# A change to a kernel

A Trainium2 kernel in raw Bass. Each change is traced through the code before it is run; then its result is given, and at the end why.

## The inputs

From the reference program:

~~~python
kernel_name = 'mk_gnn_resnorm_d2_gnn_r8_0d7f06'
~~~

The reference program's inputs, by name, type and shape:

~~~text
x: float32 [12500, 128]
src: int32 [212500]
dst: int32 [212500]
edge_attr_128: float32 [212500, 128]
L0_gnn_WQ: float32 [128, 128]
L0_gnn_WK: float32 [128, 128]
L0_gnn_WV: float32 [128, 128]
L0_gnn_WE: float32 [128, 128]
L0_gnn_bn_gamma: float32 [128]
L0_gnn_bn_beta: float32 [128]
L1_gnn_W: float32 [128, 128]
L1_gnn_att_src: float32 [128]
L1_gnn_att_dst: float32 [128]
L1_gnn_bias_gat: float32 [128]
L1_gnn_W1: float32 [128, 128]
L1_gnn_b1: float32 [128]
L1_gnn_g1: float32 [128]
L1_gnn_be1: float32 [128]
L1_gnn_W2: float32 [128, 128]
L1_gnn_b2: float32 [128]
L1_gnn_g2: float32 [128]
L1_gnn_be2: float32 [128]
~~~

## The kernel

This version passes the check below. Parts that the changes do not touch are left out, as marked.

~~~python
from contextlib import ExitStack
import concourse.bass as bass
from concourse import mybir
F32 = mybir.dt.float32
I32 = mybir.dt.int32
ALU = mybir.AluOpType
ACT = mybir.ActivationFunctionType
AX = mybir.AxisListType.X
P = 128
D = 128
H = 8
DH = D // H
N = 12500
E = 212500
G = 512
NG = -(-N // G)
NP = NG * G
T = G // P
NB = NP // P
CE = 512
K = CE // P
U, V = 8, 16
B = 8
STAGES = 3
NC = -(-(-(-E // CE)) // V) * V
CR = 104
CJ = NC // CR
W = 64
SG = N // NG
ROW1 = 132
LAST = E - (NC - 1) * CE
# ... lines 32 to 39 left out
LEAD = 2
# ... lines 41 to 44 left out
SLOPE = 0.2
# ... lines 46 to 50 left out
    def __init__(self, eng, sem, start=0):
        self.eng, self.sem, self.start, self.n = eng, sem, start, 0
# ... lines 53 to 58 left out
def lead(eng, sems, by):
    for sem in sems:
        eng.sem_inc(sem, by)
# ... lines 62 to 69 left out
def over_groups_ahead(eng, body, slots=2):
# ... lines 71 to 77 left out
def over_chunks(eng, body, last, slots):
    turns = last // slots - 1
    with eng.Fori(0, turns) as turn:
        for u in range(slots):
            body(turn * slots + u, u, False)
    for c in range(turns * slots, last):
        body(c, c % slots, True)
# ... lines 85 to 99 left out
    base = eng.value_load(m["base_row"][0:1, bass.ds(c, 1)], min_val=0, max_val=N - 1)
    return nc.s_assert_within(base + j * W, 0, N - 1, skip_runtime_bounds_check_because="j*64 is at most the chunk's "
                              "largest destination less base[c]")
def base_registers(eng, ctx, n, name):
    return [ctx.enter_context(eng.register(name=f"{name}{i}")) for i in range(n)]
def load_bases(eng, m, regs, c):
    eng.load(regs, m["base_row"][0:1, bass.ds(c, len(regs))])
def known_base(nc, eng, reg):
    return nc.s_assert_within(eng.snap(reg), 0, N - 1, skip_runtime_bounds_check_because="a chunk's base is one of its destinations")
def at(i, n):
    return bass.ds(i * n, n)
# ... lines 111 to 115 left out
def landed(i, slot, each, slots):
    return before(i, slot, each, slots) + each
def build(nc, xt, xk, src_cols, dst_rows, dst_cols, edges, weights, vectors, out):
    with ExitStack() as ctx:
        def sb(name, shape, dt=F32):
            return ctx.enter_context(nc.sbuf_tensor(name, shape, dt))
# ... lines 122 to 136 left out
        m["acc"] = sb("acc", [P, 2, NP])
        m["dst_local"] = sb("dst_local", [P, NC, K])
# ... lines 139 to 141 left out
        m["ident"] = sb("ident", [P, P])
# ... lines 143 to 150 left out
        m["third"] = sb("third", [P, NP])
        m["raw"] = sb("raw", [P, 4, K, W])
        m["pw"] = sb("pw", [P, 2, K, W])
        m["off"] = sb("off", [P, K, W])
# ... lines 155 to 164 left out
        sem = lambda name: counted(nc, ctx, m, name)
        sb = lambda name, shape, dt=F32: ctx.enter_context(nc.sbuf_tensor(name, shape, dt))
        ps = lambda name, shape: ctx.enter_context(nc.psum_tensor(name, shape, F32))
        acc = m["acc"]
# ... lines 169 to 198 left out
        sums_out, turned = sem("sums_out"), sem("spread_and_turned")
        gated, scored = sem("gated"), sem("scored")
        weighed, valued, summed, added = sem("weighed"), sem("valued"), sem("summed"), sem("added")
        mult, clear = sem("mult"), sem("cleared")
# ... lines 203 to 216 left out
        ps_sum = ps("ps_sum", [P, 2, CE // 2])
        ps_turn = ps("ps_turn", [P, 2, CE])
        ps_iota = ps("ps_iota", [P, CE])[:, 0:W]
        regs = ctx.enter_context(ExitStack())
# ... lines 221 to 230 left out
            def load_window(u, j):
                base = known_base(nc, sp, bases[j])
                sp.dma_start(qw[:, u % 4], m["q_table"][bass.ds(base, W), :]).then_inc(window_in[u % 4], 16)
# ... lines 234 to 266 left out
            def body(c, v, peeled):
                if v == 0:
                    load_bases(sp, m, bases[0:V - 4] if peeled else bases, c + 4)
                sp.wait_ge(turned, c + 1)
                if not (peeled and c + 4 >= NC):
                    load_local(c + 4, v)
                    load_edges(c + 4, v)
                    load_window(v, v)
                if v % B == 5 and not (peeled and c + 11 >= NC):
                    sp.wait_ge(kv_in[7], landed(c, v % U, 16 * K, U))
                    load_src((c - v) * K + (v // B + 2) * (B * K), v // B)
# ... lines 278 to 294 left out
            def gather(c, v, last=False):
                u, i = v % U, v // B
                if u == 0:
                    pool.wait_ge(src_in[i], landed(c, v, 16, V))
                alone(pool, m["passed"])
                for k in range(-(-LAST // P) if last else K):
                    nc.gpsimd.indirect_dma_start(
                        out=kv[:, u, k, 0:2 * D], out_offset=None, in_=m["kv_table"],
                        in_offset=bass.IndirectOffsetOnAxis(ap=idx[:, i, u * K + k:u * K + k + 1],
                                                            axis=0)).then_inc(kv_in[u], 16)
# ... lines 305 to 308 left out
            def body(c, v, peeled):
                pool.wait_ge(summed, c + 1 + LEAD)
                gather(c + U, (v + U) % V, peeled and c + U == NC - 1)
# ... lines 312 to 349 left out
            def sum_up(c, u):
                b = u % 2
                pe.wait_ge(hot_ready, c + 1)
                pe.wait_ge(valued, c + 1)
                pe.wait_ge(sums_out, c - 1 + LEAD)
                for k in range(K):
                    mm = nc.tensor.matmul(ps_sum[0:W, b, 0:D + H], hot[:, u % 4, k], kv[:, u, k, D:ROW0],
                                          start=(k == 0), stop=(k == K - 1))
                mm.then_inc(summed, 1)
# ... lines 359 to 362 left out
                nc.tensor.matmul(ps_turn[:, b, 0:W], sums[:, b, 0:D], m["ident"][0:W, 0:W], start=True, stop=True)
                nc.tensor.matmul(ps_turn[0:H, b, W:2 * W], sums[:, b, D:D + H], m["ident"][0:W, 0:W],
                                 start=True, stop=True).then_inc(turned, 1)
            spread_out(0, 0, True)
            spread_out(1, 1, True)
            def body(c, u, peeled):
                sum_up(c, u)
                if not (peeled and c + 2 >= NC):
                    spread_out(c + 2, (u + 2) % U)
                turn_sums(c, u)
# ... lines 373 to 398 left out
            def weigh(c, u):
                act.wait_ge(scored, c + 1)
                nc.scalar.activation(kv[:, u, :, 2 * D:ROW0], score[:, u % 2].rearrange("p (k h) -> p k h", h=H),
                                     ACT.Exp).then_inc(weighed, 1)
            weigh(0, 0)
            def body(c, u, peeled):
                keep_sums(c, u)
                if not (peeled and c + 1 >= NC):
                    weigh(c + 1, (u + 1) % U)
# ... lines 408 to 424 left out
            do(nc.vector.tensor_copy(m["dst_local"][:], cols_i))
# ... lines 426 to 428 left out
            do(nc.vector.tensor_tensor(m["dst_local"][:], m["dst_local"][:],
                                       base_all[:].unsqueeze(2).to_broadcast([P, NC, K]), ALU.subtract))
# ... lines 431 to 468 left out
            def add_up(c, u):
                b = u % 2
                window = acc[:, 0:2, bass.ds(known_base(nc, dve, bases[u]), W)]
                dve.wait_ge(turned, c + 1 + LEAD)
                dve.wait_ge(added, c + LEAD)
                nc.vector.tensor_tensor(window, window, ps_turn[:, b, 0:2 * W].rearrange("p (a w) -> p a w", w=W),
                                        ALU.add).then_inc(added, 1)
# ... lines 476 to 485 left out
            def body(c, u, peeled):
                if u == 0:
                    load_bases(dve, m, bases, c)
                if not (peeled and c + 1 >= NC):
                    attend(c + 1, (u + 1) % U)
                if not (peeled and c + 3 >= NC):
                    one_hot(c + 3, (u + 3) % U)
                    one_hot_turned(c + 3, (u + 3) % U)
                if not (peeled and c + 1 >= NC):
                    value(c + 1, (u + 1) % U)
                add_up(c, u)
# ... lines 497 to 499 left out
        sem = lambda name: counted(nc, ctx, m, name)
        sb = lambda name, shape, dt=F32: ctx.enter_context(nc.sbuf_tensor(name, shape, dt))
        ps = lambda name, shape: ctx.enter_context(nc.psum_tensor(name, shape, F32))
        src_in, edge_in, kv_in = sem("far0_src_in"), sem("far0_edge_in"), sem("far0_kv_in")
        hot_ready, turned, copied = sem("far0_hot_ready"), sem("far0_turned"), sem("far0_copied")
        spread, scored, weighed = sem("far0_spread"), sem("far0_scored"), sem("far0_weighed")
        valued, summed, added, step = sem("far0_valued"), sem("far0_summed"), sem("far0_added"), sem("far0_step")
# ... lines 507 to 515 left out
        ps_eh, ps_q, ps_sum = ps("far0_ps_eh", [P, K, D]), ps("far0_ps_q", [P, K, D]), ps("far0_ps_sum", [P, CE])
# ... lines 517 to 519 left out
            def body(c, j, visit):
                sp.dma_start(idx[:], src_cols[:, at(c, K)]).then_inc(src_in, 16)
                base = window_base(nc, sp, m, c, j)
                sp.dma_start(qw[:], m["q_table"][bass.ds(base, W), :]).then_inc(edge_in, 16)
                sp.dma_start(eat[:], edges[bass.ds(c, 1)].rearrange("a d e -> d (a e)")).then_inc(edge_in, 16)
                sp.wait_ge(added, visit * 2)
# ... lines 526 to 528 left out
            def body(c, j, visit):
                pool.wait_ge(src_in, visit * 16)
                alone(pool, m["passed"])
                for k in range(K):
                    nc.gpsimd.indirect_dma_start(
                        out=kv[:, k], out_offset=None, in_=m["kv_table"],
                        in_offset=bass.IndirectOffsetOnAxis(ap=idx[:, k:k + 1], axis=0)).then_inc(kv_in, 16)
# ... lines 536 to 543 left out
                    mm = nc.tensor.transpose(ps_hott[0:W, at(k, P)], hot[:, k], m["ident"][:])
# ... lines 545 to 562 left out
            def body(c, j, visit):
                act.wait_ge(turned, visit)
                nc.scalar.copy(hott[:], ps_hott[0:W, :]).then_inc(copied, 1)
                act.wait_ge(scored, visit)
                nc.scalar.activation(pex[:].rearrange("p k h -> p (k h)"), score[:], ACT.Exp).then_inc(weighed, 1)
# ... lines 568 to 575 left out
                nc.vector.tensor_tensor(hot[:], m["dst_local"][:, bass.ds(c, 1), :].rearrange("p a k -> p (a k)")
                                        .unsqueeze(2).to_broadcast([P, K, W]),
                                        nodes[:].unsqueeze(1).to_broadcast([P, K, W]),
                                        ALU.is_equal).then_inc(hot_ready, 1)
# ... lines 580 to 602 left out
        last = nc.vector.bn_stats(stats[:, k], y[:, k])
# ... lines 604 to 606 left out
        last = nc.vector.bn_aggr(mv[:, k], stats[:, k])
# ... lines 608 to 611 left out
def nodes0(nc, m, xt):
    with ExitStack() as ctx:
        done_with, m["used"] = m["used"], []
        sem = lambda name: counted(nc, ctx, m, name)
        sb = lambda name, shape, dt=F32: ctx.enter_context(nc.sbuf_tensor(name, shape, dt))
        ps = lambda name, shape: ctx.enter_context(nc.psum_tensor(name, shape, F32))
# ... lines 618 to 628 left out
        acc, third, vec, w = m["acc"], m["third"], m["vec"], m["w"]
        rate, both = m["rate"], m["both"]
        inv = sb("inv", [P, NB * H])
        stats = sb("bn_slices", [P, NG, 6])
        mv, scale, shift = sb("bn_mv", [P, 2]), sb("bn_scale", [P, 1]), sb("bn_shift", [P, 1])
# ... lines 634 to 681 left out
        def _(pe):
            nc.tensor.matmul(ps_wide[:, 0, 0:D], w[:, W1G], m["ident"][:], start=True, stop=True).then_inc(wt_turned, 1)
            def turn_den(piece):
                first, end = DEN_PIECES[piece]
                for i in range((end - first) * T):
                    mm = nc.tensor.matmul(ps_rows[:, piece, at(i, H)], acc[0:H, 1, at(first * T + i, P)],
                                          m["ident"][0:H, 0:H], start=True, stop=True)
                mm.then_inc(den_turned, 1)
            def spread_inv(g):
# ... lines 691 to 693 left out
                for k in range(T):
                    mm = nc.tensor.matmul(ps_wide[:, g % 2, at(k, P)], y[:, g % 4, at(k, P)], m["ident"][:], start=True, stop=True)
# ... lines 696 to 712 left out
            def variance(g):
# ... lines 714 to 716 left out
                for k in range(T):
                    mm = nc.tensor.matmul(ps_small[:, g % 2, k:k + 1], sq[:, g % 2, at(k, P)], over_d[:], start=True, stop=True)
                mm.then_inc(var_made, 1)
            def multiply(g):
# ... lines 721 to 723 left out
                for k in range(T):
                    mm = nc.tensor.matmul(ps_xl[:, g % 2 * T + k, 0:ROW1], third[:, at(g * T + k, P)], waug[:],
# ... lines 726 to 739 left out
        def _(act):
            act.wait_ge(wt_turned, 1)
            nc.scalar.copy(w1gt[:], ps_wide[:, 0, 0:D]).then_inc(wt_copied, 1)
            for g in range(NG):
# ... lines 744 to 748 left out
                nc.scalar.copy(y[:, g % 4].rearrange("p (b d) -> p b d", d=DH),
                               inv[:, at(g, T * H)].unsqueeze(2).to_broadcast([P, T * H, DH])).then_inc(inv_wide, 1)
            act.wait_ge(ct_ready, 1)
            for g in range(NG):
# ... lines 753 to 755 left out
                nc.scalar.activation(sq[:, g % 2], ps_wide[:, g % 2], ACT.Square, bias=ct[:]).then_inc(sq_ready, 1)
                nc.scalar.activation(third[:, at(g, G)], ps_wide[:, g % 2], ACT.Identity, bias=ct[:]).then_inc(yc_ready, 1)
        @block.vector
        def _(dve):
            do = Steps(dve, h_step).ordered
            nc.vector.memset(over_d[:], 1.0 / D).then_inc(prepared, 1)
            nc.vector.tensor_scalar(centre_w[:], m["ident"][:], 1.0 / D, None, ALU.subtract).then_inc(prepared, 1)
# ... lines 763 to 769 left out
            def divide(g):
                part = acc[:, 0, at(g, G)]
                dve.wait_ge(inv_spread, g + 1)
                nc.vector.tensor_tensor(part, part, ps_wide[:, g % 2], ALU.mult).then_inc(divided, 1)
            def slice_stats(g):
                dve.wait_ge(h_ready, g + 1)
                nc.vector.bn_stats(stats[:, g], acc[:, 0, at(g, SG)]).then_inc(counted_slices, 1)
# ... lines 777 to 791 left out
            nc.vector.tensor_scalar(mv[:, 1:2], mv[:, 1:2], NORM_EPS, None, ALU.add).then_inc(bn_var, 1)
            dve.wait_ge(bn_dev, 1)
            nc.vector.tensor_tensor(scale[:], dev[:], vec[:, GAMMA0:GAMMA0 + 1], ALU.mult).then_inc(scale_ready, 1)
            dve.wait_ge(scale_ready, 1)
            def add_x(g):
                if g >= 4:
                    dve.wait_ge(centred, g - 3)
                nc.vector.scalar_tensor_tensor(y[:, g % 4], acc[:, 0, at(g, G)], scale[:], third[:, at(g, G)], ALU.mult,
                                               ALU.add).then_inc(y_ready, 1)
            def add_eps(g):
# ... lines 802 to 804 left out
                nc.vector.tensor_scalar(lvar[:, g % 2], ps_small[:, g % 2, 0:T], NORM_EPS, None, ALU.add).then_inc(ln_var, 1)
            def scale_rows(g):
# ... lines 807 to 811 left out
                nc.vector.tensor_tensor(xl[:, g % 4], ps_xl[:, at(g % 2, T), 0:ROW1],
                                        rate[:, at(g, T)].unsqueeze(2).to_broadcast([P, T, ROW1]), ALU.mult).then_inc(scaled, 1)
            do(nc.vector.tensor_tensor(shift[:], mv[:, 0:1], scale[:], ALU.mult))
            nc.vector.tensor_tensor(shift[:], vec[:, BETA0:BETA0 + 1], shift[:], ALU.subtract).then_inc(shift_ready, 1)
# ... lines 816 to 823 left out
                    add_x(g + 3)
                if g >= 1:
                    scale_rows(g - 1)
            scale_rows(NG - 1)
def edges1(nc, m, src_cols):
    with ExitStack() as ctx:
        sem = lambda name: ctx.enter_context(nc.semaphore(name))
# ... lines 831 to 842 stand in the diff
        self_step, self_ready, self_spread, self_kept = sem("self_step"), sem("self_ready"), sem("self_spread"), sem("self_kept")
        rate_spread, x1_ready, row_turned, row_kept = sem("rate_spread"), sem("x1_ready"), sem("row_turned"), sem("row_kept")
# ... lines 845 to 864 stand in the diff
        acc, third = m["acc"], m["third"]
        rate, both, self_logit = m["rate"], m["both"], m["self_logit"]
        x1t = acc[:, 1].rearrange("p (g n) -> p g n", n=G)
        ad = off.rearrange("p k w -> p (k w)")[0:NB, 0:P]
        @block.sync
        def _(sp):
# ... lines 871 to 902 stand in the diff
        def _(pool):
            def gather(c, u, last=False):
                if u % B == 0:
                    pool.wait_ge(src_in[u // B], landed(c, u, 16, V))
                alone(pool, m["passed"])
                for k in range(-(-LAST // P) if last else K):
                    nc.gpsimd.indirect_dma_start(
                        out=xg[:, u, k], out_offset=None, in_=m["xl_table"],
                        in_offset=bass.IndirectOffsetOnAxis(ap=idx[:, u // B, u % B * K + k:u % B * K + k + 1],
# ... lines 912 to 924 stand in the diff
                    pe.wait_ge(x1_ready, g - 1)
                for k in range(T):
                    mm = nc.tensor.matmul(ps_lg[:, g % 2, at(k, P)], rate[:, g * T + k:g * T + k + 1].to_broadcast([P, P]),
                                          m["ident"][:], start=True, stop=True)
                mm.then_inc(rate_spread, 1)
            def spread_self(g):
                pe.wait_ge(self_ready, 1)
                if g >= 2:
                    pe.wait_ge(self_kept, g - 1)
                for k in range(T):
                    mm = nc.tensor.matmul(ps_lg[:, 2 + g % 2, at(k, P)],
                                          self_logit[:, g * T + k:g * T + k + 1].to_broadcast([P, P]),
                                          m["ident"][:], start=True, stop=True)
                mm.then_inc(self_spread, 1)
            def turn_row(g):
# ... lines 940 to 942 left out
                if g >= 2:
                    pe.wait_ge(row_kept, g - 1)
                nc.tensor.matmul(ps_tops[:, g % 2], m["w"][:, W1G], x1t[:, g], start=True, stop=True).then_inc(row_turned, 1)
            spread_rate(0)
            for g in range(NG):
                spread_self(g)
                if exists(g + 1):
# ... lines 950 to 986 stand in the diff
                act.wait_ge(self_spread, g + 1)
                act.wait_ge(x1_ready, g + 1)
                nc.scalar.copy(third[:, at(g, G)], ps_lg[:, 2 + g % 2]).then_inc(self_kept, 1)
# ... lines 990 to 1027 stand in the diff
            nc.vector.tensor_copy(ps_iota, m["iota"][:]).then_inc(set_up, 1)
            dve.wait_ge(set_up, 2)
            nc.vector.tensor_tensor(self_logit, both[:, :, 0], both[:, :, 1], ALU.add).then_inc(self_step, 1)
            dve.wait_ge(self_step, 1)
            nc.vector.scalar_tensor_tensor(self_logit, self_logit, SLOPE, self_logit, ALU.mult, ALU.max).then_inc(self_ready, 1)
            def make_x1(g):
                dve.wait_ge(rate_spread, g + 1)
                nc.vector.tensor_tensor(x1t[:, g], third[:, at(g, G)], ps_lg[:, g % 2], ALU.mult).then_inc(x1_ready, 1)
            def set_ones(b):
                dve.wait_ge(x1_stored[b], 16 * 5)
                dve.wait_ge(row_turned, 5 * b + 5)
                nc.vector.memset(acc[:, 1, at(b, 5 * G)], 1.0).then_inc(ones_set, 1)
            for g in range(NG):
                make_x1(g)
                if g % 5 == 4 and g >= 10:
                    set_ones(g // 5 - 2)
            set_ones(NG // 5 - 2)
            set_ones(NG // 5 - 1)
            dve.wait_ge(ones_set, NG // 5)
# ... lines 1047 to 1137 stand in the diff
        sb = lambda name, shape, dt=F32: ctx.enter_context(nc.sbuf_tensor(name, shape, dt))
        ps = lambda name, shape: ctx.enter_context(nc.psum_tensor(name, shape, F32))
        ones_set = sem("far1_ones_set")
        src_in, ad_in, xl_in = sem("far1_src_in"), sem("far1_ad_in"), sem("far1_xl_in")
        summed_logit, largest, turned = sem("far1_summed_logit"), sem("far1_largest"), sem("far1_turned")
        column, spread, shifted = sem("far1_column"), sem("far1_spread"), sem("far1_shifted")
        weighed, summed, added, step = sem("far1_weighed"), sem("far1_summed"), sem("far1_added"), sem("far1_step")
        idx = sb("far1_idx", [P, K], I32)
        adw = sb("far1_adw", [P, W])
        xg = sb("far1_xg", [P, K, ROW1])
        nodes = sb("far1_nodes", [P, W])
        ones = sb("far1_ones", [P, P])
        lg, off, pw = sb("far1_lg", [P, K, W]), sb("far1_off", [P, K, W]), sb("far1_pw", [P, K, W])
        top, newm, drop, fade = (sb(f"far1_{n}", [P, W]) for n in ("top", "newm", "drop", "fade"))
        col = sb("far1_col", [W, 1])
        ps_top, ps_max, ps_sum = ps("far1_ps_top", [P, G]), ps("far1_ps_max", [P, G]), ps("far1_ps_sum", [P, CE])
        acc, third = m["acc"], m["third"]
        block = ctx.enter_context(nc.Block())
        @block.sync
        def _(sp):
            def body(c, j, visit):
                sp.dma_start(idx[:], src_cols[:, at(c, K)]).then_inc(src_in, 16)
                base = window_base(nc, sp, m, c, j)
                sp.dma_start(adw[:], m["ad_row"][bass.ds(base, W)].partition_broadcast(P)).then_inc(ad_in, 16)
                sp.wait_ge(added, visit)
            over_far_windows(sp, m, body)
        @block.gpsimd
        def _(pool):
            def body(c, j, visit):
                pool.wait_ge(src_in, visit * 16)
                alone(pool, m["passed"])
                for k in range(K):
                    nc.gpsimd.indirect_dma_start(
                        out=xg[:, k], out_offset=None, in_=m["xl_table"],
                        in_offset=bass.IndirectOffsetOnAxis(ap=idx[:, k:k + 1], axis=0)).then_inc(xl_in, 16)
            over_far_windows(pool, m, body)
        @block.tensor
        def _(pe):
            pe.wait_ge(ones_set, 1)
            def body(c, j, visit):
                pe.wait_ge(largest, visit)
                alone(pe, m["passed"])
                nc.tensor.transpose(ps_top[0:W, 0:P], top[:], m["ident"][:]).then_inc(turned, 1)
                pe.wait_ge(column, visit)
                nc.tensor.matmul(ps_max[:, 0:W], col[:].to_broadcast([W, P]), m["ident"][0:W, 0:W],
                                 start=True, stop=True).then_inc(spread, 1)
                pe.wait_ge(weighed, visit)
                for k in range(K):
                    nc.tensor.matmul(ps_sum[:, 0:W], xg[:, k, 0:D], pw[:, k], start=(k == 0), stop=(k == K - 1))
                for k in range(K):
                    mm = nc.tensor.matmul(ps_sum[:, W:2 * W], ones[:], pw[:, k], start=(k == 0), stop=(k == K - 1))
                mm.then_inc(summed, 1)
            over_far_windows(pe, m, body)
        @block.scalar
        def _(act):
            def body(c, j, visit):
                act.wait_ge(ad_in, visit * 16)
                act.wait_ge(xl_in, visit * (16 * K))
                for k in range(K):
                    last = nc.scalar.activation(lg[:, k], adw[:], ACT.Identity, bias=xg[:, k, D:D + 1])
                last.then_inc(summed_logit, 1)
                base = window_base(nc, act, m, c, j)
                act.wait_ge(shifted, visit)
                nc.scalar.activation(fade[:], drop[:], ACT.Exp)
                nc.scalar.copy(third[:, bass.ds(base, W)], newm[:])
                nc.scalar.activation(pw[:], lg[:], ACT.Exp).then_inc(weighed, 1)
            over_far_windows(act, m, body)
        @block.vector
        def _(dve):
            nc.vector.memset(ones[:], 1.0).then_inc(ones_set, 1)
            dve.sem_inc(step, 6)
            def body(c, j, visit):
                do = Steps(dve, step, visit * 6).ordered
                do(nc.vector.tensor_tensor(nodes[:], m["iota"][:], m["shifts"][:, bass.ds(j, 1)].to_broadcast([P, W]),
                                           ALU.add))
                do(nc.vector.tensor_tensor(off[:], m["dst_local"][:, bass.ds(c, 1), :].rearrange("p a k -> p (a k)")
                                           .unsqueeze(2).to_broadcast([P, K, W]),
                                           nodes[:].unsqueeze(1).to_broadcast([P, K, W]), ALU.not_equal))
                dve.wait_ge(summed_logit, visit)
                do(nc.vector.scalar_tensor_tensor(lg[:], lg[:], SLOPE, lg[:], ALU.mult, ALU.max))
                do(nc.vector.scalar_tensor_tensor(lg[:], off[:], MASKED, lg[:], ALU.mult, ALU.add))
                nc.vector.tensor_reduce(top[:], lg[:].rearrange("p k w -> p w k"), AX, ALU.max).then_inc(largest, 1)
                dve.wait_ge(turned, visit)
                nc.vector.tensor_reduce(col[:], ps_top[0:W, 0:P], AX, ALU.max).then_inc(column, 1)
                base = window_base(nc, dve, m, c, j)
                running = third[:, bass.ds(base, W)]
                dve.wait_ge(spread, visit)
                do(nc.vector.tensor_tensor(newm[:], running, ps_max[:, 0:W], ALU.max))
                nc.vector.tensor_tensor(drop[:], running, newm[:], ALU.subtract)
                nc.vector.tensor_tensor(lg[:], lg[:], newm[:].unsqueeze(1).to_broadcast([P, K, W]),
                                        ALU.subtract).then_inc(shifted, 1)
                window = acc[:, 0:2, bass.ds(base, W)]
# ... lines 1230 to 1236 left out
def nodes1(nc, m, out):
    with ExitStack() as ctx:
        sem = lambda name: ctx.enter_context(nc.semaphore(name))
        sb = lambda name, shape, dt=F32: ctx.enter_context(nc.sbuf_tensor(name, shape, dt))
        ps = lambda name, shape: ctx.enter_context(nc.psum_tensor(name, shape, F32))
        acc, vec, w, third = m["acc"], m["vec"], m["w"], m["third"]
# ... lines 1243 to 1254 left out
        bias = sb("bias_both", [P, 1])
# ... lines 1256 to 1263 left out
        scale, shift, dev = sb("scale1", [P, 2]), sb("shift1", [P, 2]), sb("dev1", [P, 2])
# ... lines 1265 to 1300 left out
        def _(pe):
# ... lines 1302 to 1316 left out
            for g in range(NG):
# ... lines 1318 to 1323 left out
                for k in range(T):
                    nc.tensor.matmul(ps_y[:, g % 4, k], third[:, at(g * T + k, P)], centre2[:], start=True, stop=False)
                    mm = nc.tensor.matmul(ps_y[:, g % 4, k], r[:, g % 4, at(k, P)], centre1[:], start=False, stop=True)
                mm.then_inc(y_turned, 1)
        @block.scalar
        def _(act):
# ... lines 1330 to 1334 left out
            def second_odd(g):
                act.wait_ge(lin2, g + 1)
                nc.scalar.activation(acc[:, 1, at(g, SG)], ps_lin[:, g % 4, 0:SG], ACT.Identity,
                                     bias=vec[:, B2:B2 + 1]).then_inc(odd_out, 1)
# ... lines 1339 to 1367 left out
            nc.vector.tensor_scalar(centre1[:], m["ident"][:], 1.0 / D, None, ALU.subtract).then_inc(centres_made, 1)
            nc.vector.tensor_scalar(centre2[:], m["ident"][:], 1.0 / D, 2.0, ALU.subtract, ALU.mult).then_inc(centres_made, 1)
# ... lines 1370 to 1469 left out
~~~

## The check

Each version is built for the chip and then run in the instruction-level simulator with its race detector on. The run must end, and the outputs must be finite and agree with the reference within bounds. A version can fail by a data race, a semaphore race, a deadlock, NaN or inf, wrong values, a read of memory that it has not written, or a refusal by the build. The simulator fills memory that was never written with NaN and refuses most reads of bytes that still belong to an earlier tile.

## Change 1, to the kernel above

~~~diff
--- before.py
+++ after.py
@@ -831,12 +831,12 @@
         sb = lambda name, shape, dt=F32: ctx.enter_context(nc.sbuf_tensor(name, shape, dt))
         ps = lambda name, shape: ctx.enter_context(nc.psum_tensor(name, shape, F32))
         src_in = [sem(f"src1_in{i}") for i in range(2)]
-        ad_in = [sem(f"ad_in{u}") for u in range(U)]
+        ad_in = [sem(f"ad_in{u}") for u in range(4)]
         xl_in = m["rows_in"]
         past = [16 * K * (NC // U) - (16 * (K - 1) if u == U - 1 else 0) if u < U else 0 for u in range(V)]
         summed_logit, leaky, off_ready, masked = sem("summed_logit"), sem("leaky"), sem("off_ready"), sem("masked")
-        largest, turned, column = sem("largest"), sem("max_turned_and_spread"), sem("max_column")
-        max_step, shifted = sem("max_step"), sem("shifted")
+        largest, turned, column = sem("largest"), sem("max_turned"), sem("max_column")
+        spread, max_step, shifted = sem("max_spread"), sem("max_step"), sem("shifted")
         weighed, summed, rescaled, added, set_up = sem("weighed1"), sem("summed1"), sem("rescaled"), sem("added1"), sem("set_up")
         max_written, slots_summed = sem("max_written"), sem("slots_summed")
         ad_turned, ad_copied, ad_stored = sem("ad_turned"), sem("ad_copied"), sem("ad_stored")
@@ -845,20 +845,21 @@
         x1_stored = [sem(f"x1_stored{b}") for b in range(NG // 5)]
         ones_set = sem("ones_set1")
         idx = sb("idx1", [P, 2, B * K], I32)
-        adw = sb("adw", [P, U, W])
+        adw = sb("adw", [P, 4, W])
         xg = sb("xg", [P, V, K, ROW1])
         ones = m["w"][:, WQ]
         raw, off, pw = m["raw"], m["off"], m["pw"]
-        top = sb("top", [P, 2, W])
-        col = sb("col", [W, 2])
+        top = sb("top", [P, 2, 2, W])
+        col = sb("col", [W, 2, 2])
         newm = sb("newm", [P, 2, W])
-        drop = sb("drop", [P, 2, W])
+        fade = sb("fade", [P, 2, 2, W])
         pws = sb("pws", [P, 2, W])
         ps_lg = ps("ps_lg", [P, 4, G])
-        lg, fade = ps_lg[:, :, 0:K * W].rearrange("p b (k w) -> p b k w", w=W), ps_lg[:, :, K * W:(K + 1) * W]
+        lg = ps_lg.rearrange("p b (i k w) -> p b i k w", i=2, w=W)
         ps_tops = ps("ps_tops", [P, 2, G])
-        ps_top, ps_max = ps_tops[:, :, 0:P], ps_tops[:, :, P:P + W]
-        ps_sum = ps("ps_sum1", [P, 2, CE // 2])
+        ps_turned = ps_tops[0:W, :, 0:2 * P].rearrange("p b (i e) -> p b i e", i=2)
+        ps_max = ps_tops[:, :, 2 * P:2 * P + 2 * W].rearrange("p b (i w) -> p b i w", i=2)
+        ps_sum = ps("ps_sum1", [P, CE])[:, 0:4 * W].rearrange("p (i w) -> p i w", i=2)
         ps_iota = ps("ps_iota1", [P, G])[:, 0:W]
         regs = ctx.enter_context(ExitStack())
         block = ctx.enter_context(nc.Block())
@@ -871,32 +872,34 @@
             def load_src(first, i):
                 sp.dma_start(idx[:, i], src_cols[:, bass.ds(first, B * K)]).then_inc(src_in[i], 16)
             bases = base_registers(sp, regs, U, "sp1_base")
-            def load_window(u):
-                base = known_base(nc, sp, bases[u])
-                sp.dma_start(adw[:, u], m["ad_row"][bass.ds(base, W)].partition_broadcast(P)).then_inc(ad_in[u], 16)
+            def load_window(u, j):
+                base = known_base(nc, sp, bases[j])
+                sp.dma_start(adw[:, u % 4], m["ad_row"][bass.ds(base, W)].partition_broadcast(P)).then_inc(ad_in[u % 4], 16)
             load_src(0, 0)
             load_src(B * K, 1)
-            load_bases(sp, m, bases, 0)
+            load_bases(sp, m, bases[0:4], 0)
             sp.wait_ge(ad_copied, 1)
             sp.dma_start(m["ad_row"].rearrange("(n p) -> n p", p=P), ad).then_inc(ad_stored, 16)
             sp.wait_ge(x1_ready, 1)
             sp.dma_start(m["x1t_table"][:, at(0, G)], x1t[:, 0]).then_inc(x1_stored[0], 16)
             sp.wait_ge(ad_stored, 16)
-            for u in range(U):
-                load_window(u)
+            for u in range(4):
+                load_window(u, u)
             for g in range(1, NG):
                 sp.wait_ge(x1_ready, g + 1)
                 sp.dma_start(m["x1t_table"][:, at(g, G)], x1t[:, g]).then_inc(x1_stored[g // 5], 16)
-            def body(c, u, peeled):
-                if u % U == 0 and not (peeled and c + U >= NC):
-                    load_bases(sp, m, bases, c + U)
-                sp.wait_ge(largest, c + 1)
-                if not (peeled and c + U >= NC):
-                    load_window(u % U)
+            def body(p, v, peeled):
+                c, u = p * 2, 2 * v
+                if u % U == 0 and not (peeled and c + 4 >= NC):
+                    load_bases(sp, m, bases[0:min(U, NC - 4 - c)] if peeled else bases, c + 4)
+                sp.wait_ge(summed_logit, p + 1)
+                if not (peeled and c + 4 >= NC):
+                    for i in range(2):
+                        load_window(u + i, u % U + i)
                 if u % B == 0 and not (peeled and c + 2 * B >= NC):
                     sp.wait_ge(xl_in[u + B - 1], landed(c, u, 16 * K, V) + past[u + B - 1])
                     load_src((c - u) * K + (u // B + 2) * (B * K), u // B)
-            over_chunks(sp, body, NC, V)
+            over_chunks(sp, body, NC // 2, V // 2)
             for finished in m["used"]:
                 sp.sem_clear(finished)
         @block.gpsimd
@@ -912,13 +915,13 @@
                                                             axis=0)).then_inc(xl_in[u], 16)
             for u in range(V):
                 gather(u, u)
-            def body(c, u, peeled):
-                pool.wait_ge(summed, c + 1 + LEAD)
-                gather(c + V, u, peeled and c + V == NC - 1)
-            over_chunks(pool, body, NC - V, V)
+            def body(p, v, peeled):
+                pool.wait_ge(summed, p + 1)
+                for i in range(2):
+                    gather(p * 2 + V + i, 2 * v + i, peeled and p * 2 + V + i == NC - 1)
+            over_chunks(pool, body, (NC - V) // 2, V // 2)
         @block.tensor
         def _(pe):
-            lead(pe, [summed], LEAD)
             nc.tensor.matmul(ps_tops[0:NB, 0, 0:P], both[:, :, 1], m["ident"][:], start=True, stop=True).then_inc(ad_turned, 1)
             def spread_rate(g):
                 if g >= 2:
@@ -950,37 +953,37 @@
                     spread_rate(g + 1)
                 turn_row(g)
             pe.wait_ge(row_kept, NG)
-            def turn_top(c, u):
-                pe.wait_ge(largest, c + 1)
-                nc.tensor.matmul(ps_top[0:W, u % 2, 0:P], top[:, u % 2], m["ident"][:], start=True, stop=True).then_inc(turned, 1)
-            def spread_max(c, u):
-                pe.wait_ge(column, c + 1)
-                mm = nc.tensor.matmul(ps_max[:, u % 2, 0:W], col[:, u % 2:u % 2 + 1].to_broadcast([W, P]),
-                                      m["ident"][0:W, 0:W], start=True, stop=True)
-                if isinstance(c, int) and c == NC - 1:
-                    mm.then_inc(turned, 1)
-            def sum_up(c, u):
-                b = u % 2
-                pe.wait_ge(slots_summed, c + 1)
-                for k in range(K):
-                    nc.tensor.matmul(ps_sum[:, b, 0:W], xg[:, u, k, 0:D], pw[:, b, k], start=(k == 0), stop=(k == K - 1))
-                nc.tensor.matmul(ps_sum[:, b, W:2 * W], ones, pws[:, b], start=True, stop=True).then_inc(summed, 1)
-            for c in range(3):
-                turn_top(c, c)
-                spread_max(c, c)
-            turn_top(3, 3)
-            sum_up(0, 0)
-            def body(c, u, peeled):
-                if not (peeled and c + 3 >= NC):
-                    spread_max(c + 3, (u + 3) % V)
-                if not (peeled and c + 4 >= NC):
-                    turn_top(c + 4, (u + 4) % V)
-                if not (peeled and c + 1 >= NC):
-                    sum_up(c + 1, (u + 1) % V)
-            over_chunks(pe, body, NC, V)
+            def turn_top(p, v):
+                pe.wait_ge(largest, p + 1)
+                for i in range(2):
+                    mm = nc.tensor.matmul(ps_turned[:, v % 2, i], top[:, v % 2, i], m["ident"][:], start=True, stop=True)
+                mm.then_inc(turned, 1)
+            def spread_max(p, v):
+                pe.wait_ge(column, p + 1)
+                for i in range(2):
+                    mm = nc.tensor.matmul(ps_max[:, 1 - v % 2, i], col[:, v % 2, i:i + 1].to_broadcast([W, P]),
+                                          m["ident"][0:W, 0:W], start=True, stop=True)
+                mm.then_inc(spread, 1)
+            def sum_up(p, v):
+                pe.wait_ge(slots_summed, p + 1)
+                for i in range(2):
+                    for k in range(K):
+                        nc.tensor.matmul(ps_sum[:, i, 0:W], xg[:, 2 * v + i, k, 0:D], pw[:, i, k], start=(k == 0), stop=(k == K - 1))
+                    mm = nc.tensor.matmul(ps_sum[:, i, W:2 * W], ones, pws[:, i], start=True, stop=True)
+                mm.then_inc(summed, 1)
+            def body(b, v, peeled):
+                there = lambda ahead: not (isinstance(b, int) and not 0 <= b + ahead < NC // 2)
+                if there(2):
+                    spread_max(b + 2, (v + 2) % (V // 2))
+                if there(4):
+                    turn_top(b + 4, (v + 4) % (V // 2))
+                if there(1):
+                    sum_up(b + 1, (v + 1) % (V // 2))
+            for b in range(-4, 0):
+                body(b, b, True)
+            over_chunks(pe, body, NC // 2, V // 2)
         @block.scalar
         def _(act):
-            lead(act, [weighed], LEAD)
             act.wait_ge(ad_turned, 1)
             nc.scalar.copy(ad, ps_tops[0:NB, 0, 0:P]).then_inc(ad_copied, 1)
             for g in range(NG):
@@ -990,38 +993,38 @@
                 act.wait_ge(row_turned, g + 1)
                 nc.scalar.copy(acc[:, 0, at(g, G)], ps_tops[:, g % 2]).then_inc(row_kept, 1)
             bases = base_registers(act, regs, V + 2, "act1_base")
-            def weigh(c, u, j, first=False):
-                b = u % 2
-                base = known_base(nc, act, bases[j])
-                act.wait_ge(shifted, c + 1)
-                if not first:
-                    act.wait_ge(summed, c - 1 + LEAD)
-                nc.scalar.copy(third[:, bass.ds(base, W)], newm[:, b]).then_inc(max_written, 1)
-                nc.scalar.activation(fade[:, u % 4], drop[:, b], ACT.Exp)
-                nc.scalar.activation(pw[:, b], lg[:, u % 4], ACT.Exp).then_inc(weighed, 1)
-            def logits(c, u, first=False):
-                if not first:
-                    act.wait_ge(weighed, c - 3 + LEAD)
-                act.wait_ge(ad_in[u % U], landed(c, u % U, 16, U))
-                short = 16 * (K - -(-LAST // P)) if isinstance(c, int) and c == NC - 1 else 0
-                act.wait_ge(xl_in[u], landed(c, u, 16 * K, V) + past[u] - short)
-                for k in range(K):
-                    last = nc.scalar.activation(raw[:, u % 4, k], adw[:, u % U], ACT.Identity, bias=xg[:, u, k, D:D + 1])
+            def weigh(p, v, j):
+                for i in range(2):
+                    base = known_base(nc, act, bases[j + i])
+                    act.wait_ge(shifted, p * 2 + i + 1)
+                    if i == 0 and not (isinstance(p, int) and p == 0):
+                        act.wait_ge(summed, p)
+                    nc.scalar.copy(third[:, bass.ds(base, W)], newm[:, i]).then_inc(max_written, 1)
+                    nc.scalar.activation(fade[:, v % 2, i], fade[:, v % 2, i], ACT.Exp)
+                    nc.scalar.activation(pw[:, i], lg[:, v % 4, i], ACT.Exp).then_inc(weighed, 1)
+            def logits(p, v):
+                if not (isinstance(p, int) and p < 2):
+                    act.wait_ge(leaky, p - 1)
+                for i in range(2):
+                    c, u = p * 2 + i, 2 * v + i
+                    act.wait_ge(ad_in[u % 4], landed(c, u % 4, 16, 4))
+                    short = 16 * (K - -(-LAST // P)) if isinstance(c, int) and c == NC - 1 else 0
+                    act.wait_ge(xl_in[u], landed(c, u, 16 * K, V) + past[u] - short)
+                    for k in range(K):
+                        last = nc.scalar.activation(raw[:, 2 * (v % 2) + i, k], adw[:, u % 4], ACT.Identity, bias=xg[:, u, k, D:D + 1])
                 last.then_inc(summed_logit, 1)
-            for c in range(4):
-                logits(c, c, True)
+            def body(b, v, peeled):
+                there = lambda ahead: not (isinstance(b, int) and not 0 <= b + ahead < NC // 2)
+                if v == 0:
+                    load_bases(act, m, bases[0:V] if peeled else bases, b * 2)
+                if there(5):
+                    logits(b + 5, (v + 5) % (V // 2))
+                if there(1):
+                    weigh(b + 1, (v + 1) % (V // 2), 2 * v + 2)
             load_bases(act, m, bases[0:2], 0)
-            weigh(0, 0, 0, True)
-            weigh(1, 1, 1, True)
-            logits(4, 4)
-            def body(c, u, peeled):
-                if u == 0:
-                    load_bases(act, m, bases[0:V] if peeled else bases, c)
-                if not (peeled and c + 2 >= NC):
-                    weigh(c + 2, (u + 2) % V, u + 2)
-                if not (peeled and c + 5 >= NC):
-                    logits(c + 5, (u + 5) % V)
-            over_chunks(act, body, NC, V)
+            for b in range(-5, 0):
+                body(b, b, True)
+            over_chunks(act, body, NC // 2, V // 2)
         @block.vector
         def _(dve):
             nc.vector.memset(ones, 1.0).then_inc(set_up, 1)
@@ -1047,91 +1050,97 @@
             dve.wait_ge(self_kept, NG)
             dve.wait_ge(row_kept, NG)
             dve.wait_ge(ad_stored, 16)
-            def find_off(c, u):
-                t = raw[:, u % 4]
-                dve.wait_ge(summed_logit, c + 1)
-                nc.vector.scalar_tensor_tensor(lg[:, u % 4], t, SLOPE, t, ALU.mult, ALU.max).then_inc(leaky, 1)
-                nc.vector.tensor_tensor(off[:], m["dst_local"][:, bass.ds(c, 1), :].rearrange("p a k -> p (a k)")
+            def max_column(p, v):
+                dve.wait_ge(turned, p + 1)
+                if not (isinstance(p, int) and p == 0):
+                    dve.wait_ge(spread, p)
+                nc.vector.tensor_reduce(col[:, v % 2], ps_turned[:, v % 2], AX, ALU.max).then_inc(column, 1)
+            def leak(p, v):
+                t = raw[:, at(v % 2, 2)].rearrange("p i k w -> p (i k w)")
+                dve.wait_ge(summed_logit, p + 1)
+                nc.vector.scalar_tensor_tensor(ps_lg[:, v % 4], t, SLOPE, t, ALU.mult, ALU.max).then_inc(leaky, 1)
+            def find_off(p, i):
+                if not (isinstance(p, int) and p == 0 and i == 0):
+                    dve.wait_ge(masked, p * 2 + i)
+                nc.vector.tensor_tensor(off[:], m["dst_local"][:, bass.ds(p * 2 + i, 1), :].rearrange("p a k -> p (a k)")
                                         .unsqueeze(2).to_broadcast([P, K, W]),
                                         ps_iota.unsqueeze(1).to_broadcast([P, K, W]),
                                         ALU.not_equal).then_inc(off_ready, 1)
-            def mask(c, u):
-                t = lg[:, u % 4]
-                dve.wait_ge(off_ready, c + 1)
-                dve.wait_ge(leaky, c + 1)
+            def mask(p, v, i):
+                t = lg[:, v % 4, i]
+                dve.wait_ge(off_ready, p * 2 + i + 1)
+                dve.wait_ge(leaky, p + 1)
                 nc.vector.scalar_tensor_tensor(t, off[:], MASKED, t, ALU.mult, ALU.add).then_inc(masked, 1)
-            def find_top(c, u):
-                dve.wait_ge(masked, c + 1)
-                nc.vector.tensor_reduce(top[:, u % 2], lg[:, u % 4].rearrange("p k w -> p w k"), AX,
+            def find_top(p, v):
+                dve.wait_ge(masked, p * 2 + 2)
+                nc.vector.tensor_reduce(top[:, v % 2], lg[:, v % 4].rearrange("p i k w -> p i w k"), AX,
                                         ALU.max).then_inc(largest, 1)
-            def max_column(c, u):
-                b = u % 2
-                dve.wait_ge(turned, c + 1)
-                nc.vector.tensor_reduce(col[:, b:b + 1], ps_top[0:W, b, 0:P], AX, ALU.max).then_inc(column, 1)
-            bases = base_registers(dve, regs, U + 2, "dve1_base")
-            def new_max(c, u, j, first=False):
-                b = u % 2
-                running = third[:, bass.ds(known_base(nc, dve, bases[j]), W)]
-                if not first:
-                    dve.wait_ge(max_written, c)
-                dve.wait_ge(turned, c + 2)
-                nc.vector.tensor_tensor(newm[:, b], running, ps_max[:, b, 0:W], ALU.max).then_inc(max_step, 1)
+            bases = base_registers(dve, regs, V + 2, "dve1_base")
+            def new_max(p, v, i, j):
+                running = third[:, bass.ds(known_base(nc, dve, bases[j + i]), W)]
+                if not (isinstance(p, int) and p == 0 and i == 0):
+                    dve.wait_ge(max_written, p * 2 + i)
+                dve.wait_ge(spread, p + 1)
+                nc.vector.tensor_tensor(newm[:, i], running, ps_max[:, 1 - v % 2, i], ALU.max).then_inc(max_step, 1)
                 return running
-            def shift(c, u, running):
-                b = u % 2
-                dve.wait_ge(max_step, c + 1)
-                nc.vector.tensor_tensor(drop[:, b], running, newm[:, b], ALU.subtract)
-                nc.vector.tensor_tensor(lg[:, u % 4], lg[:, u % 4], newm[:, b].unsqueeze(1).to_broadcast([P, K, W]),
+            def shift(p, v, i, running):
+                dve.wait_ge(max_step, p * 2 + i + 1)
+                nc.vector.tensor_tensor(fade[:, v % 2, i], running, newm[:, i], ALU.subtract)
+                nc.vector.tensor_tensor(lg[:, v % 4, i], lg[:, v % 4, i], newm[:, i].unsqueeze(1).to_broadcast([P, K, W]),
                                         ALU.subtract).then_inc(shifted, 1)
-            def sum_slots(c, u):
-                dve.wait_ge(weighed, c + 1 + LEAD)
-                nc.vector.tensor_reduce(pws[:, u % 2], pw[:, u % 2].rearrange("p k w -> p w k"), AX,
-                                        ALU.add).then_inc(slots_summed, 1)
-            def rescale(c, u, j):
-                window = acc[:, 0:2, bass.ds(known_base(nc, dve, bases[j]), W)]
-                dve.wait_ge(weighed, c + 1 + LEAD)
-                nc.vector.tensor_tensor(window, window, fade[:, u % 4].unsqueeze(1).to_broadcast([P, 2, W]),
+            def sum_slots(p, v):
+                dve.wait_ge(weighed, p * 2 + 2)
+                nc.vector.tensor_reduce(pws[:], pw.rearrange("p i k w -> p i w k"), AX, ALU.add).then_inc(slots_summed, 1)
+            def rescale(p, v, i, j):
+                window = acc[:, 0:2, bass.ds(known_base(nc, dve, bases[j + i]), W)]
+                if not (isinstance(p, int) and p == 0 and i == 0):
+                    dve.wait_ge(added, p * 2 + i)
+                dve.wait_ge(weighed, p * 2 + i + 1)
+                nc.vector.tensor_tensor(window, window, fade[:, v % 2, i].unsqueeze(1).to_broadcast([P, 2, W]),
                                         ALU.mult).then_inc(rescaled, 1)
                 return window
-            def add_up(c, u, window):
-                dve.wait_ge(rescaled, c + 1)
-                dve.wait_ge(summed, c + 1 + LEAD)
-                nc.vector.tensor_tensor(window, window, ps_sum[:, u % 2, 0:2 * W].rearrange("p (a w) -> p a w", w=W),
+            def add_up(p, i, window):
+                dve.wait_ge(rescaled, p * 2 + i + 1)
+                dve.wait_ge(summed, p + 1)
+                nc.vector.tensor_tensor(window, window, ps_sum[:, i].rearrange("p (a w) -> p a w", w=W),
                                         ALU.add).then_inc(added, 1)
+            def body(b, v, peeled):
+                there = lambda ahead: not (isinstance(b, int) and not 0 <= b + ahead < NC // 2)
+                ahead = lambda n: (v + n) % (V // 2)
+                if v == 0:
+                    load_bases(dve, m, bases[0:V] if peeled else bases, b * 2)
+                if there(2):
+                    max_column(b + 2, ahead(2))
+                if there(4):
+                    leak(b + 4, ahead(4))
+                    find_off(b + 4, 0)
+                    mask(b + 4, ahead(4), 0)
+                    find_off(b + 4, 1)
+                if there(1):
+                    running = new_max(b + 1, ahead(1), 0, 2 * v + 2)
+                if there(4):
+                    mask(b + 4, ahead(4), 1)
+                if there(1):
+                    shift(b + 1, ahead(1), 0, running)
+                if there(4):
+                    find_top(b + 4, ahead(4))
+                if there(0):
+                    window = rescale(b, v, 0, 2 * v)
+                if there(1):
+                    running = new_max(b + 1, ahead(1), 1, 2 * v + 2)
+                if there(0):
+                    add_up(b, 0, window)
+                if there(1):
+                    shift(b + 1, ahead(1), 1, running)
+                if there(0):
+                    window = rescale(b, v, 1, 2 * v)
+                    add_up(b, 1, window)
+                if there(1):
+                    sum_slots(b + 1, ahead(1))
             load_bases(dve, m, bases[0:2], 0)
-            for c in range(4):
-                if c >= 1:
-                    max_column(c - 1, c - 1)
-                find_off(c, c)
-                if c >= 2:
-                    running = new_max(c - 2, c - 2, c - 2, c == 2)
-                mask(c, c)
-                if c >= 2:
-                    shift(c - 2, c - 2, running)
-                find_top(c, c)
-            sum_slots(0, 0)
-            def body(c, u, peeled):
-                done = lambda ahead: peeled and c + ahead >= NC
-                if u == 0:
-                    load_bases(dve, m, bases[0:U] if peeled else bases, c)
-                if not done(3):
-                    max_column(c + 3, (u + 3) % U)
-                if not done(4):
-                    find_off(c + 4, (u + 4) % U)
-                if not done(2):
-                    running = new_max(c + 2, (u + 2) % U, u + 2)
-                if not done(4):
-                    mask(c + 4, (u + 4) % U)
-                if not done(2):
-                    shift(c + 2, (u + 2) % U, running)
-                window = rescale(c, u, u)
-                if not done(4):
-                    find_top(c + 4, (u + 4) % U)
-                add_up(c, u, window)
-                if not done(1):
-                    sum_slots(c + 1, (u + 1) % U)
-                dve.wait_ge(added, c + 1)
-            over_chunks(dve, body, NC, U)
+            for b in range(-4, 0):
+                body(b, b, True)
+            over_chunks(dve, body, NC // 2, V // 2)
 def far_windows1(nc, m, src_cols):
     with ExitStack() as ctx:
         sem = lambda name: ctx.enter_context(nc.semaphore(name))
~~~

### Trace

**Step 1. The hunks in order.**
- Semaphores: `ad_in` goes from 8 to 4; `turned` is split into `turned` and `spread`.
- Buffers: `adw` has 4 slots; `top`, `col` and `fade` (now SBUF, replacing `drop`) are per pair of chunks. `lg` fills a whole `ps_lg` bank. `ps_turned` and `ps_max` lie in `ps_tops`, and `ps_sum` is one bank.
- SP: the loop runs over pairs p, windows load 4 ahead, and the wait is `summed_logit >= p + 1`.
- Pool: two gathers per pair after `summed >= p + 1`; the lead on `summed` is removed.
- PE, ACT, DVE: bodies per pair b, with a prologue at negative b; the lead on `weighed` is removed.

**Step 2. Sizes.** NC = 416, so there are 208 pairs in 8 slots. PSUM takes 4 + 2 + 1 + 1 = 8 banks, as before. `lg` is 2·4·64 = 512 floats; `ps_turned` uses columns 0:256 and `ps_max` 256:384. SBUF gains `fade` (1 KiB) and half a KiB in `top` and loses 1 KiB in `adw` and `drop`, so space is level. `mask`, `shift`, `new_max` and `add_up` each take one PSUM input; `fade` in SBUF is legal for both engines.

**Step 3. Base indices in the prologue.** `body(b, b, True)` passes v = b < 0. At b = -1, `ahead(1)` = 0 and j = `2 * v + 2` = 0, so `bases[0]` and `bases[1]` are read, both loaded by `load_bases(..., bases[0:2], 0)`. In the loop at v = 7, j + i reaches 17 of 18 registers. The last full load is at b = 192, columns 384..401; the peeled load at b = 200 covers 400..415, and `there(1)` stops at b = 206 with index 15. On SP at c = 408, `min(8, 4)` = 4 bases cover chunks 412..415. Every index is in range.

**Step 4. Can the prologue stall?** ACT(-5) runs `logits(0)`. ACT(-4) runs `logits(1)`, DVE(-4) leak(0) to `find_top(0)`, PE(-4) `turn_top(0)`. ACT(-3) runs `logits(2)`: it needs `leaky >= 1` and `ad_in[0] >= 32` for chunk 4, which SP loads after `summed_logit >= 1`. DVE(-2) `max_column(0)` leads to PE(-2) `spread_max(0)`. ACT(-1) runs `logits(4)`, which needs `leaky >= 3` from DVE(-2), then `weigh(0)`. DVE(-1) `new_max(0,1)` needs `max_written >= 1`, which ACT gives after `shifted >= 1`. In steady state `logits(b+5)` needs the gather of pair b+5, issued after `summed >= b - 2`, and `weigh(b+1)` needs `summed >= b + 1` from PE(b-1). SP's `xl_in[7]` wait at p = 0 is met by the prologue gathers. No cycle forms.

**Step 5. Is `ps_sum` overwritten while read?** It is now single. `sum_up(b+1)` waits for `slots_summed >= b + 2`, incremented by the last instruction of DVE(b), after both `add_up(b, ·)`. `add_up(b+1)` waits for `summed >= b + 2`. The groups inside the bank finish one after another, so a later `start=True` clears bits only of finished groups. This closes.

**Step 6. `ps_tops` banks.** Take b = 0. DVE(0) reads `ps_turned` bank 0 (`max_column(2)`) and `ps_max[:, 1 - 1]`, also bank 0. PE(0) `spread_max(2)` writes bank 1 after `column >= 3`; the last reads of bank 1 were in DVE(-1), earlier on that engine. `turn_top(4)` writes bank 0 after `largest >= 5`, which follows `max_column(2)` and `new_max(1,0)`. But DVE(0) issues `find_top(4)` before `new_max(b + 1, ahead(1), 1, ...)`, which reads `ps_max[:, 0, 1]`, bank 0, columns 320:384, partitions 0..127.

PE(0) `turn_top(4)` writes bank 0, columns 0:256, partitions 0..63, with only `pe.wait_ge(largest, 5)` and the earlier `column >= 3`. Neither comes after `new_max(1,1)`. Does the read wait for the write? It waits for `max_written >= 3` and `spread >= 2`. `spread` 2 comes from PE(-1), before `turn_top(4)`. `max_written` 3 comes from ACT(0) `weigh(1)`, i = 0, after `shifted >= 3` and `summed >= 1`, which is `sum_up(0)`, the end of PE(-1). Before it, `rescale(0,0)` waits for `weighed >= 1` only. No wait reaches `turned >= 5`.

The same holds at b = -1: `max_column(1)` and `ps_max[:, 1 - 0]` are bank 1, and PE(-1) `turn_top(3)` writes bank 1 after `largest >= 4`, while `new_max(0,1)` reads bank 1 after `find_top(3)`. In general `turn_top(b+4)` writes bank b % 2 and `ps_max` of pair b+1 is in bank 1 - (b+1) % 2 = b % 2, so the pair recurs up to b = 203. The Trainium skill, "PSUM — Partial Sum Buffer", states that two engines on one bank and quadrant collide even at disjoint columns. Quadrants 0 and 1 are shared here. In the earlier version the single `new_max` came before `find_top`, so `largest` ordered it; the second `new_max` has lost that order. A PE write and a DVE read of one bank are unordered.

**Step 7. `lg` banks.** `leak(b+4)` writes bank b % 4, last read by ACT `weigh(b)`; `sum_slots(b)` in DVE(b-1) waited for `weighed >= 2b + 2`, which closes that reuse. Within pair b+1 both halves share one bank. ACT's `Exp` of `lg[.., 0]` follows `shifted >= 2b + 3` and the `third` copy. DVE's `shift(b+1, 1)` writes `lg[.., 1]` after `new_max(b+1,1)`, which waits for `max_written >= 2b + 3`. That increment is on the copy, two instructions before the `Exp`. At b = -1 no `rescale` runs, and at b ≥ 0 `rescale(b,0)` waits only for `weighed >= 2b + 1`. Nothing waits for `weighed >= 2b + 3` before this write, so ACT reads columns 0:256 while DVE may write columns 256:512 of the same bank. A second unordered bank pair stands here.

**Step 8. Remaining buffers.** `raw` slots alternate by pair and `logits(p)` waits for `leaky >= p - 1`, the read by `leak(p-2)`. `adw` is reloaded after `summed_logit >= p + 1`, one DMA in flight per semaphore, and `landed(c, u % 4, 16, 4)` matches. `xg` reuse waits for `summed >= p + 1`, which follows `logits(p)` through the chain. `pw` is rewritten after `summed >= p`. `fade[:, v % 2]` of pair b+1 was last read in DVE(b-1), before `added` waits. `newm[:, i]` is rewritten after `max_written`. `top` slot b % 2 is rewritten after `turned >= b + 3`. Byte-level reuse holds throughout.

**Step 9. Weighing.** The build fits, the waits form no cycle, and byte-level dependencies are closed. Two bank-level pairs have no order on any schedule: `turn_top(b+4)` against `new_max(b+1, 1)` in `ps_tops`, and the ACT `Exp` against `shift(b+1, 1)` in `ps_lg`. Both are first met at b = -1, before any values could go wrong. The forecast is a data race reported as a PSUM bank conflict.

Verdict before the run: it fails with a data race (chance of passing: 14 in 100).

### Result

The version failed with a data race.

~~~text
PsumBankConflict: PSUM bank conflict (core 0): PE WRITE(ps_tops) and the earlier DVE READ(ps_tops) both use PSUM bank 5, partitions 0-31, and nothing orders them: the earlier instruction is DVE instruction #3550 and engine PE is only synchronized with DVE instructions through #3549.
Prior Instruction I-7798 : DVE TensorTensor out=[dt.float32@newm_set+64:[[128, 128], [1, 64]]] in=[dt.float32@third_set:R[DVE_tmp_7801][[12800, 128], [1, 64]], dt.float32@ps_tops_set+832:[[1024, 128], [1, 64]]] op=AluOpType.max  update:S[max_step]++1
Current Instruction I-6508 :  PE Matmult wait:S[largest]>=4 out=[dt.float32@ps_tops_set+512:[[1024, 64], [1, 128]]] in=[dt.float32@ident_set:[[128, 128], [1, 128]], dt.float32@top_set+128:[[256, 128], [1, 64]]] start_tensor_calc=True stop_tensor_calc=True tile_size=(128, 64) tile_position=(0, 0) 
~~~

## Trying a fix

Step 6 found this fault: DVE #3550 is `new_max(0, 1)`, PE's `largest` >= 4 ends at #3549, `find_top(3)`, and bank 5 is bank 1 of `ps_tops`. Both orders missing in steps 6 and 7 must be supplied: `find_top` after the read, `shift(p, 1)` after `weighed`.

~~~diff
--- before.py
+++ after.py
@@ -1086,4 +1086,6 @@
             def shift(p, v, i, running):
                 dve.wait_ge(max_step, p * 2 + i + 1)
+                if i == 1:
+                    dve.wait_ge(weighed, p * 2 + 1)
                 nc.vector.tensor_tensor(fade[:, v % 2, i], running, newm[:, i], ALU.subtract)
                 nc.vector.tensor_tensor(lg[:, v % 4, i], lg[:, v % 4, i], newm[:, i].unsqueeze(1).to_broadcast([P, K, W]),
@@ -1123,10 +1125,10 @@
                 if there(1):
                     shift(b + 1, ahead(1), 0, running)
-                if there(4):
-                    find_top(b + 4, ahead(4))
                 if there(0):
                     window = rescale(b, v, 0, 2 * v)
                 if there(1):
                     running = new_max(b + 1, ahead(1), 1, 2 * v + 2)
+                if there(4):
+                    find_top(b + 4, ahead(4))
                 if there(0):
                     add_up(b, 0, window)
~~~

`largest` now follows both reads of `ps_max`, so `turn_top(b + 4)` cannot meet them. `weighed >= 2p + 1` follows the first `Exp`, so `shift(p, 1)` has the `ps_lg` bank alone. The new risk is a deadlock: `weigh(p)`, i = 0, needs only `shifted >= 2p + 1` and `summed >= p`, both produced earlier, so none is expected. Buffers and counts stay as they are. What remains is a fault hidden behind the first, perhaps in a left-out line; a pass is likely. Chance of passing: 84 in 100.

The patched version passed the check.

The run confirms that the reported conflict is gone and that no deadlock follows; it tested both hunks together, so the `weighed` wait is not proven alone, and the patched version was not run on a chip. The patch cures the fault. It gives up `find_top` before the `max_written` wait, and holds the SBUF subtraction into `fade` too. By the code, a `max_step` wait in `turn_top` would also order the `ps_tops` pair; it was not run. "needs only" is false: `logits(p + 4)` and its waits come first on ACT.

## Why change 1 failed

The deciding rule comes from the Trainium skill, "PSUM — Partial Sum Buffer": two engines in one bank and quadrant collide even at different addresses, with an error status and wrong reads. On a chip the fault strikes whenever the two accesses overlap in time. In the earlier kernel the single `new_max` came before `find_top`, so `largest` protected it. The change issues `new_max(b + 1, 1)` after `find_top(b + 4)`, so `largest` no longer covers that read.

The `ps_lg` pair falls under the same rule; it is real by the code, but no run reported it.

The trace in hindsight. Step 6 decided it, and holds.

Step 2 is false in "loses 1 KiB in `adw` and `drop`": the loss is 1024 + 512 = 1536 bytes. The total is level but for the 8 bytes that `col` gains. Step 7 is false in "waits only for `weighed >= 2b + 1`": for b ≥ 1 `rescale(b,0)` also waits for `added >= 2b`, which does not order the pair.

The result settles which of the two bank pairs is reported first. The `landed` counts in steps 4 and 8 rested on `before`, which is left out.

To carry over. When a loop body is widened or reordered, check that every access to a PSUM bank, the second chunk's included, is ordered against another engine's next access to the same bank and quadrant. Either it comes no later than the compute instruction whose increment that engine waits for, or another wait or a barrier must cover it. Disjoint columns in one bank and quadrant give no protection.
